# A change to a kernel

A Trainium2 kernel in raw Bass. Each change is traced through the code before it is run; then its result is given, and at the end why.

## The inputs

From the reference program:

~~~python
kernel_name = 'mk_audio_tower_d2_tok_aud1d256_r4_42f6e2'
~~~

The reference program's inputs, by name, type and shape:

~~~text
x: float32 [16, 4096]
L0_attn_Q: float32 [8, 32, 64]
L0_attn_K: float32 [8, 32, 64]
L0_attn_VO: float32 [8, 64, 64]
L0_ffn_gate_w: float32 [64, 16]
L0_ffn_gate_b: float32 [16]
L0_ffn_w1: float32 [16, 64, 128]
L0_ffn_b1: float32 [16, 128]
L0_ffn_w2: float32 [16, 128, 64]
L0_ffn_b2: float32 [16, 64]
L0_ffn_gamma: float32 [64]
L0_ffn_beta: float32 [64]
L1_attn_Wqk: float32 [128, 64]
L1_attn_Wv: float32 [64, 64]
L1_attn_Wpos: float32 [8, 3]
L1_attn_bpos: float32 [8]
L1_attn_Wproj: float32 [64, 64]
L1_attn_bproj: float32 [64]
L1_attn_gating: float32 [8]
L1_ffn_router_w: float32 [8, 64]
L1_ffn_w1: float32 [8, 64, 64]
L1_ffn_b1: float32 [8, 64]
L1_ffn_w2: float32 [8, 64, 64]
L1_ffn_b2: float32 [8, 64]
~~~

## The kernel

This version passes the check below. Parts that the changes do not touch are left out, as marked.

~~~python
from contextlib import ExitStack
import numpy as np
import concourse.bass as bass
from concourse import mybir
ALU = mybir.AluOpType
ACT = mybir.ActivationFunctionType
AX = mybir.AxisListType
F32 = mybir.dt.float32
F32R = mybir.dt.float32r
BF16 = mybir.dt.bfloat16
U32 = mybir.dt.uint32
P = 128
B, SIG = 16, 4096
UP = 4
WIN = 64
NW = 255
HOP = WIN // UP
TAPS = 5
REACH = HOP + TAPS - 1
NB = WIN // 2 + 1
D = WIN
# ... lines 22 to 27 left out
NT = 2 * B
H = 8
PAIRS = H // 2
UNITS = B * PAIRS
CH = 8
# ... lines 33 to 41 stand in the diff
def bc(ap, shape):
    return ap.broadcast_to(shape)
def span(start, n):
    return slice(start, start + n) if isinstance(start, int) else bass.ds(start, n)
class Chain:
    def __init__(self, eng, sem):
        self.eng, self.sem, self.n, self.base = eng, sem, 0, 0
    def __call__(self, ins):
        self.n += 1
        ins.then_inc(self.sem, 1)
        self.eng.wait_ge(self.sem, self.base + self.n)
# ... lines 53 to 60 left out
def tower(nc, x, taps, consts, w_raw, gate_b0, w1_01, b1_0, w2_0, b2_0, gamma,
          split_sel, wpos, wproj, bproj, b1_1, w2_1, b2_1, out):
    with ExitStack() as ctx:
        def sb(name, shape, dt=F32):
            return ctx.enter_context(nc.sbuf_tensor(name, shape, dt))
        ps = ctx.enter_context(nc.psum_tensor("ps", [P, 8, 512], F32))
        res = sb("res", [P, NT, D])
        vall = sb("vall", [P, 2, H, B, D // H])
# ... lines 69 to 71 left out
        cst = sb("cst", [P, consts.shape[1]])
# ... lines 73 to 82 left out
        bprojb = sb("bprojb", [P, D])
# ... lines 84 to 95 left out
        mid = sb("mid", [P, 6 * 1024])
        x2 = big[:, 11264:15872].rearrange("p (t a d) -> p t a d", t=NT + TC, a=2)
        column_rest = [big[:, 6144 + 512 * n:6144 + 512 * n + 512] for n in range(2)]
        o_id = 0
        o_dft = o_id + P
        o_iota = o_dft + P
        o_dist = o_iota + 16
# ... lines 103 to 109 stand in the diff
        held = []
        def sem(name):
            held.append(nc.alloc_semaphore(name))
            return held[-1]
# ... lines 114 to 118 left out
        def chain(eng, name):
            return Chain(eng, sem(name))
        def tokens():
# ... lines 122 to 132 left out
            s_raw, s_pw_in, s_z2 = sem("tok_raw_weights_in"), sem("tok_pos_weights_in"), sem("tok_interp1_rest")
# ... lines 134 to 137 left out
            s_sig, s_tw, s_cst, s_w, s_wz = sem("tok_signal_in"), sem("tok_taps_in"), sem("tok_consts_in"), sem("weights_in"), sem("w_zeroed")
            s_z, s_sq, s_kw = [sem("tok_interp0"), sem("tok_interp1")], sem("tok_window_parts"), sem("tok_kernelled")
            s_tr, s_kT, s_ft, s_pw = sem("tok_turned"), sem("tok_turned_out"), sem("tok_ft"), sem("tok_power")
            s_m2, s_mag, s_arg, s_mask = sem("tok_power_sum"), sem("tok_mag"), sem("tok_arg"), sem("tok_mask")
            s_abs, s_log, s_sm = sem("tok_abs"), sem("tok_log"), sem("tok_small")
            with nc.Block() as block:
# ... lines 144 to 146 left out
                def interpolate(eng, ch, t, first_b, n):
                    ch.eng.wait_ge(s_tw, 16)
                    bs = slice(first_b, first_b + n)
                    shape = [P, n, HOP, UP]
# ... lines 151 to 217 left out
                def _(dve):
# ... lines 219 to 231 left out
                    hi, md, lo = (w64[:, s] for s in range(3))
# ... lines 233 to 296 left out
        class ColumnParts:
# ... lines 298 to 301 left out
            def turn(self, pe, c):
                if c >= 2:
                    pe.wait_ge(self.s_r, c - 1)
                for k in range(TC):
                    last = nc.tensor.transpose(ps[:, c % 2, P * k:P * k + P], x2[:, TC * c + k].rearrange("p a d -> p (a d)"), ident)
                last.then_inc(self.s_tr, 1)
            def high(self, act, c):
                act.wait_ge(self.s_tr, c + 1)
                nc.scalar.activation(self.xa[:, c], ps[:, c % 2], ACT.Copy).then_inc(self.s_hi, 1)
                if not self.copy_on_dve:
                    nc.scalar.activation(self.xb[0:D, c], ps[0:D, c % 2], ACT.Copy).then_inc(self.s_h2, 1)
# ... lines 313 to 315 left out
            def rest(self, dve, c):
# ... lines 317 to 416 left out
            def stats(self, tiles):
                for t in range(self.n):
                    last = nc.vector.bn_stats(self.parts[:, t], tiles[:, t])
                self.link(last)
            def variance(self):
                nc.vector.memset(self.step, 0.0)
                for t in range(self.n):
                    last = nc.vector.bn_aggr(self.both[:, t], self.parts[:, t])
                self.link(last)
                nc.vector.tensor_scalar(self.var, self.both[:, :, 1], EPS, None, ALU.add).then_inc(self.s_var, 1)
            def root(self, pool, i):
                pool.wait_ge(self.s_var, i + 1)
                nc.gpsimd.tensor_tensor(self.rs, self.var, self.nh, ALU.pow).then_inc(self.s_rs, 1)
            def normed(self, out_, tiles, t):
                return nc.vector.tensor_scalar(out_, tiles, self.both[:, t, 0:1], self.rs[:, t:t + 1], ALU.subtract, ALU.mult)
            def scale_twice(self, dve, i, out_, tiles):
                dve.wait_ge(self.s_rs, i + 1)
                for t in range(self.n):
                    last = self.normed(out_[:, t], bc(tiles[:, t].unsqueeze(1), [P, 2, D]), t)
                self.link(last)
# ... lines 437 to 440 left out
        def attention0():
            scale = D ** -0.5
            pos = [0]
            def take(n):
                a = big[:, pos[0]:pos[0] + n]
                pos[0] += n
                assert pos[0] <= 11264
                return a
# ... lines 449 to 471 left out
            norm = TileNorm("L0", link, norm_work, 2)
# ... lines 473 to 477 left out
            with nc.Block() as block:
                @block.tensor
                def _(pe):
                    def project(n, b, par):
                        if n == 0:
                            pe.wait_ge(s_xs, b + 1)
                        if not isinstance(b, int) or b >= 1 or n >= 1:
                            pe.wait_ge(s_out, 4 * b + n)
                        if n == 2 and (not isinstance(b, int) or b >= 2):
                            pe.wait_ge(s_add, b - 1)
                        kinds = ((0, True, False), (0, False, False), (1, False, True))
                        if n < 2:
                            for g in range(2):
                                w = (Q0, K0)[n] + P * g
                                for i, (kind, start, stop) in enumerate(kinds):
                                    last = nc.tensor.matmul(M[:, 256 * g:256 * g + 256], w64[:, i, w:w + P], xs[par][:, kind], start=start, stop=stop)
                        else:
                            c = n - 2
                            for i, (kind, start, stop) in enumerate(kinds):
                                last = nc.tensor.matmul(M, xs[par][:, kind, P * c:P * c + P], w64[:, i, V0:V0 + H * D], start=start, stop=stop)
                        last.then_inc(s_pr, 1)
# ... lines 499 to 505 left out
                    def turn(k):
                        for j in range(2):
                            for c in range(2):
                                for tq in range(2):
                                    last = nc.tensor.transpose(AT[:, j, c, P * tq:P * tq + P], e_sb[k % 2][:, j, tq, P * c:P * c + P], ident)
                        last.then_inc(s_AT, 1)
# ... lines 512 to 515 left out
                    def outputs(k):
                        par, p = at(k)
                        for c in range(2):
                            n = P - c
                            for j in range(2):
                                h = 2 * p + j
                                last = nc.tensor.matmul(O[D * j:D * j + D, par], val[par][0:n, c, D * h:D * h + D], a_sb[k % 2][0:n, j, c],
                                                        start=(p == 0 and c == 0), stop=(p == PAIRS - 1 and c == 1))
                        last.then_inc(s_PV, 1)
                    def slot(j, k, do=("unit", "turn", "pv")):
# ... lines 526 to 569 left out
                def _(act):
# ... lines 571 to 578 left out
                    def slot(j, k, do=("unit",)):
# ... lines 580 to 616 left out
                def _(dve):
# ... lines 618 to 621 left out
                    def slot(j, k, do=("inverse", "copy", "unit")):
# ... lines 623 to 636 left out
                        if p == 2 and (not known or 1 <= b <= B):
                            dve.wait_ge(s_OT, b)
                            rs = res[:, span(2 * (b - 1), 2)]
# ... lines 640 to 661 left out
                    per = 2 * (1 + 2 + 1)
# ... lines 663 to 666 left out
                def _(pool):
                    def fetch(b, par):
                        if not isinstance(b, int) or b >= 2:
                            pool.wait_ge(s_pr, 4 * (b - 1))
                        nc.gpsimd.tensor_copy(xs[par], xab[:, :, b]).then_inc(s_xs, 1)
                    def slot(j, k):
                        U = 2 * PAIRS * j + k
                        par, p = at(k)
                        b = 2 * j + par
                        pool.wait_ge(s_inv, U + 1)
                        nc.gpsimd.tensor_tensor(e_sb[k % 2], e_sb[k % 2], bc(inverse[k % 2].unsqueeze(3), [P, 2, 2, 256]), ALU.mult).then_inc(s_A, 1)
                        if p == 0 and (not isinstance(j, int) or b + 2 <= B):
                            fetch(b + 2, par)
                        if p == 3 and (not isinstance(j, int) or b >= 1):
                            norm.root(pool, b - 1)
                    for b in range(2):
                        fetch(b, b)
                    pool.wait_ge(norm.s_nh, 1)
                    pool.wait_ge(s_pad, 2)
                    for k in range(2 * PAIRS):
                        slot(0, k)
                    with pool.Fori(1, B // 2 - 1) as j:
                        for k in range(2 * PAIRS):
                            slot(j, k)
# ... lines 691 to 702 stand in the diff
        def experts_prep1():
            E = 8
            E3 = 3 * E
            t = "m1_"
            lg = mo[:, 1024:1024 + NT * E].rearrange("p (t e) -> p t e", t=NT)
            v8 = mo[:, 1536:1792].rearrange("p (t e) -> p t e", t=NT)
# ... lines 709 to 714 left out
            s_lg, s_lc = sem(t + "logits"), sem(t + "logits_out")
            s_dv, s_ex, s_c3, s_ctp, s_ct, s_zero = (sem(t + n) for n in ("gap", "gap_exp", "parts", "weights_turned", "weights_ready", "weights_zeroed"))
            s_tr, s_xc = sem(t + "turned"), sem(t + "columns")
            half = NT // 2
            with nc.Block() as block:
# ... lines 720 to 762 left out
                def _(dve):
# ... lines 764 to 780 left out
                    def combine(n):
                        s = slice(half * n, half * n + half)
                        shape = [P, half, E]
                        where = lambda dst, i: nc.vector.tensor_tensor(dst[:, s], bc(iota[:, 0:E].unsqueeze(1), shape), bc(idx[:, s, i].unsqueeze(2), shape), ALU.is_equal)
# ... lines 785 to 812 left out
        def experts1():
# ... lines 814 to 821 left out
            s_ysb, s_yt, s_fin, s_out = (sem(t + n) for n in ("sum_in_sbuf", "sum_turned", "added", "stored"))
            H1, CB, Y, YT = (lambda g, n: ps[:, 2 * g + n]), (lambda n: ps[:, 4 + n]), ps[:, 6], ps[:, 7]
            link = chain(nc.vector, t + "dve")
            with nc.Block() as block:
                @block.tensor
                def _(pe):
# ... lines 828 to 850 left out
                    def turn(c):
                        pe.wait_ge(s_ysb, c + 1)
                        if not isinstance(c, int) or c >= 1:
                            pe.wait_ge(s_fin, c)
                        for k in range(TC):
                            last = nc.tensor.matmul(YT[:, D * k:D * k + D], y_sb[:, P * k:P * k + P], fold[:], start=True, stop=True)
                        last.then_inc(s_yt, 1)
# ... lines 858 to 899 left out
                def _(dve):
                    link.eng = dve
                    def finish(c):
# ... lines 903 to 906 left out
                        nc.vector.tensor_tensor(res[:, tl], res[:, tl], yy, ALU.add).then_inc(s_fin, 1)
# ... lines 908 to 924 left out
                def _(sp):
                    def store(c):
                        sp.wait_ge(s_fin, c + 1)
                        for tq in range(2):
                            n = P - tq
                            src = res[0:n].rearrange("p (b t) d -> p b t d", t=2)
                            sp.dma_start(out[bass.ds(2 * c, 2), P * tq:P * tq + n].rearrange("b w d -> w b d"),
                                         src[:, bass.ds(2 * c, 2), tq]).then_inc(s_out, 16)
                    with sp.Fori(0, CH) as c:
                        store(c)
# ... lines 935 to 980 stand in the diff
                return slice(64 * j, 64 * j + 64)
            with nc.Block() as block:
                @block.tensor
                def _(pe):
                    def project(b, par):
# ... lines 986 to 991 stand in the diff
                    def stack(par, p):
                        for n, out_ in enumerate((QS, KS)):
                            for part in range(3):
                                last = nc.tensor.matmul(out_, selqk[:, 2 * p + n, part], parts[par][:, part], start=(part == 0), stop=(part == 2))
                        last.then_inc(s_st, 1)
                    def scores(k):
                        for j in range(2):
                            for tq in range(2):
                                last = nc.tensor.matmul(S[:, j, tq], qs[k % 4][head(j), P * tq:P * tq + P], ks[k % 4][head(j)], start=True, stop=True)
                        last.then_inc(s_S, 1)
                    def turned_scores(k):
                        for j in range(2):
                            for c in range(2):
                                last = nc.tensor.matmul(T[:, j, c], ks[k % 4][head(j), P * c:P * c + P], qm[k % 2][head(j)], start=True, stop=True)
# ... lines 1006 to 1017 stand in the diff
                        known = isinstance(j, int)
                        par, p = at(k)
                        b = 2 * j + par
                        if "unit" in do:
# ... lines 1022 to 1031 stand in the diff
                            pe.wait_ge(s_q, U + 2)
                            pe.wait_ge(s_k, U + 2)
                            scores(k + 1)
                            if p == 2:
# ... lines 1036 to 1067 stand in the diff
                                pe.wait_ge(s_E, U)
                            turned_scores(k)
                    project(0, 0)
                    pe.wait_ge(s_parts, 1)
                    stack(0, 0)
                    pe.wait_ge(s_q, 1)
                    pe.wait_ge(s_k, 1)
                    stack(0, 1)
                    scores(0)
                    for k in range(2 * PAIRS):
                        slot(0, k)
# ... lines 1079 to 1085 stand in the diff
                    def stack_out(U, k):
                        act.wait_ge(s_st, U + 1)
                        if not isinstance(U, int) or U >= 4:
# ... lines 1089 to 1094 stand in the diff
                        par, p = at(k)
# ... lines 1096 to 1117 stand in the diff
                        for k in range(2 * PAIRS):
                            slot(j, k)
# ... lines 1120 to 1139 stand in the diff
                        if not isinstance(U, int) or U >= 2:
                            dve.wait_ge(s_mtp, U - 1)
                        m = mhl[k % 2].rearrange("p t (j c) -> p t j c", j=2)[:, :, :, ROWS:ROWS + 2]
                        mt = mx.rearrange("p j t -> p t j")
                        link(nc.vector.tensor_copy(m[:, :, :, 0], mt))
                        nc.vector.tensor_tensor(m[:, :, :, 1], mt, m[:, :, :, 0], ALU.subtract).then_inc(s_mhl, 1)
                    def slot(j, k, do=("unit",)):
                        U = 2 * PAIRS * j + k
                        known = isinstance(j, int)
                        par, p = at(k)
                        b = 2 * j + par
                        if "unit" in do:
                            dve.wait_ge(s_mtp, U + 1)
                            if not known or U >= 2:
# ... lines 1154 to 1235 stand in the diff
            TURN_SUM, COLUMNS, LOGITS, WEIGHTS = 1, 0, 2, 6
            pos = [0]
            def take(n, dt=F32):
                a = big[:, pos[0]:pos[0] + n]
                pos[0] += n
                assert pos[0] <= 11264
                return a if dt == F32 else a.bitcast(dt)
# ... lines 1243 to 1247 left out
            yy, new = (take(TC * D).rearrange("p (t d) -> p t d", t=TC) for _ in range(2))
# ... lines 1249 to 1258 left out
            s_h, s_hid, s_cb, s_cbs, s_w2, s_m, s_acc = (sem("e0_" + n) for n in ("hidden", "activated", "weights_spread", "spread_in_sbuf", "second_done", "weighted", "summed"))
            s_yt, s_tot, s_fin = (sem("e0_" + n) for n in ("sum_turned", "sum_read", "added"))
            s_xf, s_tr, s_xc = (sem("e0_" + n) for n in ("x_fetched", "x_turned", "x_columns"))
            s_lg, s_lc, s_dv, s_ex, s_c3, s_ctp, s_ct = (sem("e0_" + n) for n in (
                "logits", "logits_biased", "gap", "gap_exp", "weight_parts", "weights_turned", "weights_ready"))
            s_zero, s_sel, s_selb = sem("e0_zeroed"), sem("e0_selectors_in"), sem("e0_selectors")
            H1, CB, Y, X, R = (lambda e, j: ps[:, 2 * (e % 2) + j]), ps[:, 4], ps[:, 5], ps[:, 6], ps[:, 7]
            link = chain(nc.vector, "e0_dve")
            norm = TileNorm("e0_next", link, norm_work[:, 0:64], TC)
            own = TileNorm("e0_own", link, norm_work[:, 64:128], TC)
            with nc.Block() as block:
# ... lines 1270 to 1390 left out
                def _(dve):
# ... lines 1392 to 1406 left out
                    def combine(c):
                        shape = [P, TC, E]
                        where = lambda dst, i: nc.vector.tensor_tensor(dst, bc(iota.unsqueeze(1), shape), bc(idx[:, :, i].unsqueeze(2), shape), ALU.is_equal)
# ... lines 1410 to 1422 left out
                        def split():
                            link(nc.vector.tensor_copy(c3[:, :, 0], comb))
                            link(nc.vector.tensor_tensor(pick, comb, c3[:, :, 0], ALU.subtract))
                            link(nc.vector.tensor_copy(c3[:, :, 1], pick))
                            nc.vector.tensor_tensor(c3[:, :, 2], pick, c3[:, :, 1], ALU.subtract).then_inc(s_c3, 1)
# ... lines 1428 to 1431 left out
                    def finish(c):
                        tl = span(TC * c, TC)
                        shape = [P, TC, D]
# ... lines 1435 to 1438 left out
                        def stats():
                            own.stats(yy)
                        def scale():
# ... lines 1442 to 1449 left out
                        def add():
# ... lines 1451 to 1494 left out
                def _(pool):
                    def fetch(c):
                        if not isinstance(c, int) or c >= 1:
                            pool.wait_ge(s_tr, c)
                        nc.gpsimd.tensor_copy(xf, x2[:, span(TC * c, TC)].rearrange("p t a d -> p (t a d)")).then_inc(s_xf, 1)
# ... lines 1500 to 1516 left out
                    for n, area in enumerate((c3w, x2[:, NT:NT + TC])):
                        nc.gpsimd.memset(area, 0.0).then_inc(s_zero, 1)
                        pool.wait_ge(s_zero, n + 1)
# ... lines 1520 to 1523 left out
                    pool.wait_ge(norm.s_nh, 1)
# ... lines 1525 to 1537 left out
                    sp.wait_ge(s_sel, 16)
        def attention_prep1():
            posT = big[:, 0:4096].rearrange("p (h c q) -> p h c q", h=H, c=2)
            pvT = [big[:, 4096 + 256 * n:4352 + 256 * n] for n in range(2)]
# ... lines 1542 to 1547 stand in the diff
            with nc.Block() as block:
                @block.tensor
                def _(pe):
                    def pos_turn(h):
# ... lines 1552 to 1557 left out
                    def values(c):
                        pe.wait_ge(cols.s_lo, c + 1)
                        pe.wait_ge(cols.s_h2, c + 1)
# ... lines 1561 to 1586 left out
                    pe.wait_ge(s_ptc, H)
# ... lines 1588 to 1594 left out
                def _(act):
                    nc.scalar.activation(gt, posw[:, 4], ACT.Exp, scale=-1.0).then_inc(s_g, 1)
# ... lines 1597 to 1601 left out
                    for h in range(H):
# ... lines 1603 to 1605 left out
                        nc.scalar.activation(pvT[h % 2], ps[:, 6 + h % 2, 0:256], ACT.Copy).then_inc(s_pvs, 1)
                @block.vector
                def _(dve):
                    link = chain(dve, "a1_dve")
# ... lines 1610 to 1619 stand in the diff
                            dve.wait_ge(s_pt, c + 1)
                            nc.vector.tensor_copy(posT[:, c].rearrange("p c q -> p (c q)"), ps[:, 4 + c % 2]).then_inc(s_ptc, 1)
                        if c >= 3:
                            d = c - 3
# ... lines 1624 to 1628 left out
                    for h in range(H):
                        dve.wait_ge(s_pvt, h + 1)
                        shape = [P, 2, B, D // H]
                        nc.vector.tensor_tensor(posv[:, :, :, 8 * h:8 * h + 8], ps[:, 4 + h % 2, 0:256].rearrange("p (t b d) -> p t b d", t=2, b=B),
                                                bc(pinv[:, :, h].unsqueeze(2).unsqueeze(3), shape), ALU.mult).then_inc(s_pvo, 1)
                @block.gpsimd
# ... lines 1635 to 1644 stand in the diff
        phase(experts0)
        phase(attention_prep1)
        phase(attention1)
        phase(experts_prep1)
        phase(experts1)
def tap_table():
    f = np.float32
    n = (SIG - 1) * UP + 1
    pos = (np.arange(n, dtype=f) / f(n - 1)) * f(SIG - 1)
# ... lines 1654 to 1669 left out
def constant_table():
    f = np.float32
    ident = np.eye(P, dtype=f)
    n, k = np.arange(WIN)[:, None], np.arange(WIN)[None, :]
    ang = 2 * np.pi * n / WIN
    cols = np.where(k < NB, np.cos(ang * k), np.sin(ang * (k - NB + 1)))
    dft = np.zeros((P, P))
    dft[:WIN, :WIN] = dft[WIN:, WIN:] = cols
    iota = np.tile(np.arange(16), (P, 1))
    q = np.arange(P)[:, None, None] + P * np.arange(2)[None, :, None]
    dist = (np.arange(256)[None, None, :] - q).reshape(P, 512)
    sel0 = np.zeros((P, 8, P))
    sel1 = np.zeros((P, 4, 2, 64))
    for part in range(3):
        for e in range(16):
            sel0[16 * part + e, e // 2, 64 * (e % 2):64 * (e % 2) + 64] = 1
        for e in range(8):
            sel1[8 * part + e, e // 2, e % 2] = 1
# ... lines 1688 to 1694 stand in the diff
    for p in range(PAIRS):
        for n, takes in enumerate((Q_PART, K_PART)):
            for j in range(2):
# ... lines 1698 to 1735 left out
~~~

## The check

Each version is built for the chip and then run in the instruction-level simulator with its race detector on. The run must end, and the outputs must be finite and agree with the reference within bounds. A version can fail by a data race, a semaphore race, a deadlock, NaN or inf, wrong values, a read of memory that it has not written, or a refusal by the build. The simulator fills memory that was never written with NaN and refuses most reads of bytes that still belong to an earlier tile.

## Change 1, to the kernel above

~~~diff
--- before.py
+++ after.py
@@ -33,9 +33,7 @@
 TC = NT // CH
 EPS = 1e-5
 ALPHA, BETA = 0.12, 0.9
-VW = D + 1
-OW = D + H
-VS = OW + D // H
+HS = D // H + 1
 ROWS = 6 * (D // H)
 Q_PART = (0, 0, 1, 0, 2, 1)
 K_PART = (0, 1, 0, 2, 0, 1)
@@ -103,7 +101,9 @@
         o_sel0 = o_dist + 2 * 256
         o_sel1 = o_sel0 + 8 * P
         o_neg = o_sel1 + 4 * 2 * 64
+        o_cmp = o_neg + 1
         ident = cst[:, o_id:o_id + P]
+        cmp = cst[:, o_cmp:o_cmp + 4 * HS]
         dft = cst[:, o_dft:o_dft + P]
         iota = cst[:, o_iota:o_iota + 16]
         dist = cst[:, o_dist:o_dist + 512].rearrange("p (t k) -> p t k", t=2)
@@ -691,12 +691,9 @@
                     for k in range(2 * PAIRS):
                         slot(B // 2 - 1, k)
                     norm.root(pool, B - 1)
-        v1flat = [mid[:, 0:1280].rearrange("p (c v) -> p c v", c=2), mid[:, 1280:2560].rearrange("p (c v) -> p c v", c=2)]
-        v1pad = v1flat
-        v1own = [v.rearrange("p c (h s) -> p c h s", h=H) for v in v1flat]
-        posv = mid[:, 2560:2560 + 2048].rearrange("p (t b d) -> p t b d", t=2, b=B)
-        gsum = mid[:, 4608:4624].rearrange("p (t h) -> p t h", t=2)
-        omg = mid[:, 4624:4632]
+        v1 = [mid[:, 512 * n:512 * n + 512].rearrange("p (c h s) -> p c h s", c=2, h=H) for n in range(2)]
+        posv = mid[:, 1024:1024 + 2048].rearrange("p (t b d) -> p t b d", t=2, b=B)
+        omg = mid[:, 5120:5136].rearrange("p (t h) -> p t h", t=2)
         xcol = big[:, 0:4096].rearrange("p (c q) -> p c q", c=CH)
         ct = big[:, 4096:6144].bitcast(BF16).rearrange("p (c q) -> p c q", c=CH)
         mo = big[:, 6144:16384]
@@ -935,46 +932,47 @@
                     sp.wait_ge(s_out, 16 * 2 * CH)
         def attention1():
             scale = (D // H) ** -0.5
+            QUADS = 2
             pos = [0]
             def take(n, dt=F32):
                 a = big[:, pos[0]:pos[0] + n]
                 pos[0] += n
-                assert pos[0] <= 8192
+                assert pos[0] <= 11264
                 return a if dt == F32 else a.bitcast(dt)
             parts = [take(384, BF16).rearrange("p (s q) -> p s q", s=3) for _ in range(2)]
             qs = [take(128, BF16) for _ in range(4)]
             ks = [take(128, BF16) for _ in range(4)]
             qm = [take(128, BF16) for _ in range(2)]
             mhl = [take(128, BF16).rearrange("p (t m) -> p t m", t=2) for _ in range(2)]
-            e_sb = [take(1024).rearrange("p (j c q) -> p j c q", j=2, c=2) for _ in range(2)]
+            e_sb = [take(1024).rearrange("p (j c q) -> p j c q", j=2, c=2) for _ in range(4)]
             xs = [take(256).bitcast(BF16).rearrange("p (k q) -> p k q", k=2) for _ in range(2)]
-            o_sb = [take(256)[0:OW] for _ in range(2)]
-            rest = take(256)
-            work = take(512)
+            o_sb = [take(512).rearrange("p (g q) -> p g q", g=QUADS) for _ in range(2)]
+            rest = [take(256) for _ in range(2)]
+            work = take(320)
             mx = work[:, 0:4].rearrange("p (j t) -> p j t", j=2)
             rinv = work[:, 8:24].rearrange("p (t h) -> p t h", t=2)
             rgate = work[:, 24:40].rearrange("p (t h) -> p t h", t=2)
-            asum = work[:, 40:56].rearrange("p (t h) -> p t h", t=2)
-            hsum = work[:, 64:64 + 2 * D].rearrange("p (t d) -> p t d", t=2)
-            blend = work[:, 192:192 + 2 * D].rearrange("p (t d) -> p t d", t=2)
-            oT_sb = work[:, 320:320 + P]
-            new = [take(128).rearrange("p (t d) -> p t d", t=2) for _ in range(2)]
+            blend = work[:, 64:64 + 2 * D].rearrange("p (t d) -> p t d", t=2)
+            oT_sb = work[:, 192:192 + P]
+            zero = work[:, 40:41]
             S = ps[:, 0:2].rearrange("p j (t k) -> p j t k", t=2)
             T = ps[:, 2:4].rearrange("p j (c q) -> p j c q", c=2)
-            O = ps[:, 4].rearrange("p (b q) -> p b q", b=2)
+            O = ps[:, 4].rearrange("p (g q) -> p g q", g=QUADS)
             QS, KS = ps[:, 5, 0:256], ps[:, 5, 256:512]
             QK, BT = ps[:, 6, 0:256], ps[:, 6, 256:384]
+            Y = ps[:, 6, 384:512].rearrange("p (t d) -> p t d", t=2)
             MT = ps[:, 7, 0:P].bitcast(BF16)
-            OT = ps[:, 7, P:P + 2 * OW].rearrange("p (t d) -> p t d", t=2)
-            Y = ps[:, 7, 288:288 + P].rearrange("p (t d) -> p t d", t=2)
-            s_xs, s_qkp, s_parts, s_st, s_q, s_k = (sem("L1_" + n) for n in ("xs_ready", "qk_projected", "parts_ready", "stacked", "q_in_sbuf", "k_in_sbuf"))
+            OT = ps[:, 7, P:P + 2 * H * HS].rearrange("p (t r) -> p t r", t=2)
+            by_head = OT.rearrange("p t (h s) -> p t h s", h=H)
+            s_xs, s_qkp, s_hi, s_rest, s_md, s_parts = (sem("L1_" + n) for n in ("xs_ready", "qk_projected", "qk_hi", "qk_rest", "qk_mid", "parts_ready"))
+            s_st, s_q, s_k = (sem("L1_" + n) for n in ("stacked", "q_in_sbuf", "k_in_sbuf"))
             s_S, s_mhl, s_mtp, s_qm = (sem("L1_" + n) for n in ("scores", "max_parts", "max_turned", "q_with_max"))
             s_T, s_E, s_v, s_PV, s_O = (sem("L1_" + n) for n in ("turned_scores", "exps", "values_padded", "outputs", "outputs_in_sbuf"))
             s_OT, s_otr, s_bl, s_oTp, s_oT, s_y, s_fin = (sem("L1_" + n) for n in (
                 "outputs_turned", "turned_outputs_read", "blended", "blend_turned", "blend_in_sbuf", "projected", "added"))
             s_zero = sem("L1_max_zeroed")
             link = chain(nc.vector, "L1_dve")
-            norm = TileNorm("L1", link, take(512), 2)
+            norm = TileNorm("L1", link, take(64), 2)
             def at(k):
                 return (k // PAIRS) % 2, k % PAIRS
             def head(j):
@@ -986,6 +984,8 @@
                         pe.wait_ge(s_xs, b + 1)
                         if not isinstance(b, int) or b >= 1:
                             pe.wait_ge(s_parts, b)
+                        if not isinstance(b, int) or b >= 4:
+                            pe.wait_ge(s_fin, b - 3)
                         for n, kind in enumerate((0, 0, 1)):
                             last = nc.tensor.matmul(QK, w64[:, n, QK1], xs[par][:, kind], start=(n == 0), stop=(n == 2))
                         last.then_inc(s_qkp, 1)
@@ -1006,12 +1006,12 @@
                         last.then_inc(s_T, 1)
                     def outputs(k):
                         par, p = at(k)
-                        for j in range(2):
-                            h = 2 * p + j
-                            for c in range(2):
-                                n = P - c
-                                last = nc.tensor.matmul(O[0:OW, par], v1pad[par][0:n, c, OW * h:OW * h + OW], e_sb[k % 2][0:n, j, c],
-                                                        start=(h == 0 and c == 0), stop=(h == H - 1 and c == 1))
+                        g = p // 2
+                        for c in range(2):
+                            n = P - c
+                            for i in range(4):
+                                last = nc.tensor.matmul(O[32 * i:32 * i + 32, g], v1[par][0:n, c, 4 * g + i], e_sb[(k + i // 2) % 4][0:n, i % 2, c],
+                                                        start=(c == 0), stop=(c == 1))
                         last.then_inc(s_PV, 1)
                     def slot(j, k, do=("unit", "pv", "tail")):
                         U = 2 * PAIRS * j + k
@@ -1022,10 +1022,8 @@
                             pe.wait_ge(s_mhl, U + 1)
                             if not known or U >= 1:
                                 pe.wait_ge(s_qm, U)
-                            if p == 3 and (not known or b >= 1):
-                                pe.wait_ge(s_otr, b)
-                            if p == 1 and (not known or b >= 2):
-                                pe.wait_ge(s_fin, b - 1)
+                            if p == 0 and (not known or b >= 2):
+                                pe.wait_ge(s_otr, b - 1)
                             for tq in range(2):
                                 last = nc.tensor.transpose(MT[:, P * tq:P * tq + P], mhl[k % 2][:, tq], ident_b[:])
                             last.then_inc(s_mtp, 1)
@@ -1036,32 +1034,29 @@
                                 pe.wait_ge(s_parts, b + 2)
                             stack(at(k + 2)[0], at(k + 2)[1])
                         if "tail" in do:
-                            if "unit" in do and p in (0, 2) and (not known or b >= (1 if p else 2)):
-                                pe.wait_ge(s_qm, U + 1)
-                            if p == 2 and "unit" not in do:
-                                pe.wait_ge(s_fin, b - 1)
-                            if p == 2 and (not known or b >= 1):
-                                pe.wait_ge(s_O, b)
+                            if p == 0 and "unit" in do:
+                                project(b + 1, (par + 1) % 2)
+                            if p == 2 and (not known or b >= 2):
+                                pe.wait_ge(s_bl, b - 1)
+                                nc.tensor.transpose(BT, blend.rearrange("p t d -> p (t d)"), ident).then_inc(s_oTp, 1)
+                            if p == 3 and (not known or 1 <= b <= B):
+                                if "unit" in do:
+                                    pe.wait_ge(s_qm, U + 1)
+                                pe.wait_ge(s_O, QUADS * b)
                                 for tq in range(2):
-                                    last = nc.tensor.transpose(OT[:, tq], o_sb[(par + 1) % 2][:, P * tq:P * tq + P], ident[0:OW, 0:OW])
+                                    for g in range(QUADS):
+                                        last = nc.tensor.matmul(OT[:, tq, 4 * HS * g:4 * HS * g + 4 * HS], o_sb[(par + 1) % 2][:, g, P * tq:P * tq + P], cmp, start=True, stop=True)
                                 last.then_inc(s_OT, 1)
-                            if p == 3 and (not known or b >= 1):
-                                pe.wait_ge(s_bl, b)
-                                if "unit" in do:
-                                    pe.wait_ge(s_parts, b + 2)
-                                nc.tensor.transpose(BT, blend.rearrange("p t d -> p (t d)"), ident).then_inc(s_oTp, 1)
-                            if p == 0 and (not known or b >= 2):
+                            if p == 3 and (not known or b >= 2):
                                 pe.wait_ge(s_oT, b - 1)
                                 nc.tensor.matmul(Y.rearrange("p t d -> p (t d)"), oT_sb, wps[:], start=True, stop=True).then_inc(s_y, 1)
-                            if p == 0 and "unit" in do:
-                                project(b + 1, (par + 1) % 2)
-                        if "pv" in do and (not known or U >= 2):
+                        if "pv" in do and p % 2 == 1 and (not known or U >= 3):
                             pe.wait_ge(s_E, U - 1)
-                            if p == 2:
+                            if p == 3:
                                 pe.wait_ge(s_v, b + 1)
-                                if not known or b >= 1:
-                                    pe.wait_ge(s_O, b)
-                            outputs(k - 2)
+                            if not known or U >= 5:
+                                pe.wait_ge(s_O, PAIRS * j + (k - 3) // 2)
+                            outputs(k - 3)
                         if "unit" in do:
                             pe.wait_ge(s_qm, U + 1)
                             if not known or U >= 1:
@@ -1079,7 +1074,7 @@
                     with pe.Fori(1, B // 2) as j:
                         for k in range(2 * PAIRS):
                             slot(j, k)
-                    for k in range(5):
+                    for k in range(2 * PAIRS):
                         slot(B // 2, k, ("pv", "tail") if k < 2 else ("tail",))
                 @block.scalar
                 def _(act):
@@ -1089,6 +1084,11 @@
                             act.wait_ge(s_T, U - 3)
                         nc.scalar.activation(qs[k % 4], QS, ACT.Copy).then_inc(s_q, 1)
                         nc.scalar.activation(ks[k % 4], KS, ACT.Identity, bias=cst[:, o_neg:o_neg + 1]).then_inc(s_k, 1)
+                    def high(b, par):
+                        act.wait_ge(s_qkp, b + 1)
+                        if not isinstance(b, int) or b >= 2:
+                            act.wait_ge(s_st, PAIRS * (b - 1))
+                        nc.scalar.activation(parts[par][:, 0], QK, ACT.Copy).then_inc(s_hi, 1)
                     def slot(j, k, do=("unit", "o")):
                         U = 2 * PAIRS * j + k
                         known = isinstance(j, int)
@@ -1096,22 +1096,25 @@
                         b = 2 * j + par
                         if "unit" in do:
                             stack_out(U + 2, k + 2)
-                        if p == 1 and (not known or b >= 1):
-                            act.wait_ge(s_PV, U - 1)
-                            pl = (par + 1) % 2
+                        if p == 0 and "unit" in do:
+                            high(b + 1, (par + 1) % 2)
+                        if p % 2 == 0 and (not known or b >= 1) and "o" in do:
+                            g = p // 2
+                            act.wait_ge(s_PV, QUADS * b - 1 + g)
+                            if g == 0 and (not known or b >= 3):
+                                act.wait_ge(s_OT, b - 2)
+                            nc.scalar.activation(o_sb[(par + 1) % 2][:, g], O[:, g], ACT.Copy).then_inc(s_O, 1)
+                        if p == 2 and (not known or b >= 2):
+                            act.wait_ge(s_oTp, b - 1)
                             if not known or b >= 3:
-                                act.wait_ge(s_OT, b - 2)
-                            nc.scalar.activation(o_sb[pl], O[0:OW, pl], ACT.Copy).then_inc(s_O, 1)
-                        if p == 3 and (not known or b >= 1):
-                            act.wait_ge(s_oTp, b)
-                            if not known or b >= 2:
-                                act.wait_ge(s_y, b - 1)
+                                act.wait_ge(s_y, b - 2)
                             nc.scalar.activation(oT_sb, BT, ACT.Copy).then_inc(s_oT, 1)
                         if "unit" in do:
                             act.wait_ge(s_T, U + 1)
-                            if not known or U >= 2:
-                                act.wait_ge(s_PV, U - 1)
-                            nc.scalar.activation(e_sb[k % 2], T, ACT.Exp, scale=scale).then_inc(s_E, 1)
+                            if not known or U >= 4:
+                                act.wait_ge(s_PV, PAIRS * j + k // 2 - 1)
+                            nc.scalar.activation(e_sb[k % 4], T, ACT.Exp, scale=scale).then_inc(s_E, 1)
+                    high(0, 0)
                     stack_out(0, 0)
                     stack_out(1, 1)
                     for j in range(2):
@@ -1120,20 +1123,16 @@
                     with act.Fori(2, B // 2) as j:
                         for k in range(2 * PAIRS):
                             slot(j, k)
-                    for k in range(4):
-                        slot(B // 2, k, ("o",))
+                    for k in range(2 * PAIRS):
+                        slot(B // 2, k, ("o",) if k < PAIRS else ())
                 @block.vector
                 def _(dve):
                     link.eng = dve
-                    def split(b, par):
-                        dve.wait_ge(s_qkp, b + 1)
+                    def remains(b, par):
+                        dve.wait_ge(s_hi, b + 1)
                         if not isinstance(b, int) or b >= 2:
-                            dve.wait_ge(s_st, PAIRS * (b - 1))
-                        hi, md, lo = (parts[par][:, n] for n in range(3))
-                        link(nc.vector.tensor_copy(hi, QK))
-                        link(nc.vector.tensor_tensor(rest, QK, hi, ALU.subtract))
-                        link(nc.vector.tensor_copy(md, rest))
-                        nc.vector.tensor_tensor(lo, rest, md, ALU.subtract).then_inc(s_parts, 1)
+                            dve.wait_ge(s_parts, b - 1)
+                        nc.vector.tensor_tensor(rest[par], QK, parts[par][:, 0], ALU.subtract).then_inc(s_rest, 1)
                     def maxima(U, k):
                         dve.wait_ge(s_S, U + 1)
                         link(nc.vector.tensor_reduce(mx, S[:, :, :, 0:NW], AX.X, ALU.max))
@@ -1154,82 +1153,93 @@
                                 dve.wait_ge(s_T, U - 1)
                             nc.vector.tensor_tensor(qm[k % 2], qs[k % 4], MT, ALU.add).then_inc(s_qm, 1)
                             maxima(U + 1, k + 1)
-                        if p == 2 and (not known or 1 <= b <= B):
+                        if p == 0 and "unit" in do:
+                            remains(b + 1, (par + 1) % 2)
+                        if p == 0 and (not known or b >= 3):
+                            norm.stats(res[:, span(2 * (b - 3), 2)])
+                            norm.variance()
+                        if p == 2 and (not known or b >= 3):
+                            norm.scale_twice(dve, b - 3, x2[:, span(2 * (b - 3), 2)], res[:, span(2 * (b - 3), 2)])
+                        if p == 3 and (not known or 1 <= b <= B):
                             dve.wait_ge(s_OT, b)
-                            l = OT[:, :, D:OW]
-                            link(nc.vector.reciprocal(rinv, l))
-                            link(nc.vector.tensor_tensor(rgate, rinv, bc(omg.unsqueeze(1), [P, 2, H]), ALU.mult))
-                            link(nc.vector.tensor_tensor(asum, l, rgate, ALU.mult))
-                            shape = [P, 2, H, D // H]
-                            by_head = lambda a: a.rearrange("p t (h d) -> p t h d", h=H)
+                            link(nc.vector.reciprocal(rinv, by_head[:, :, :, HS - 1]))
+                            link(nc.vector.tensor_tensor(rgate, rinv, omg, ALU.mult))
                             if not known or b >= 2:
                                 dve.wait_ge(s_oTp, b - 1)
-                            nc.vector.tensor_tensor(by_head(blend), by_head(OT[:, :, 0:D]), bc(rgate.unsqueeze(3), shape), ALU.mult).then_inc(s_otr, 1)
-                            link(nc.vector.tensor_tensor(asum, asum, gsum, ALU.add))
-                            link(nc.vector.reciprocal(asum, asum))
-                            dve.wait_ge(s_otr, b)
-                            link(nc.vector.tensor_tensor(blend, blend, posv[:, :, b - 1], ALU.add))
-                            nc.vector.tensor_tensor(by_head(blend), by_head(blend), bc(asum.unsqueeze(3), shape), ALU.mult).then_inc(s_bl, 1)
-                        if p == 0 and (not known or 2 <= b < B + 2):
+                            nc.vector.tensor_tensor(blend.rearrange("p t (h d) -> p t h d", h=H), by_head[:, :, :, 0:HS - 1],
+                                                    bc(rgate.unsqueeze(3), [P, 2, H, D // H]), ALU.mult).then_inc(s_otr, 1)
+                        if p == 3 and (not known or b >= 2):
                             dve.wait_ge(s_y, b - 1)
-                            link(nc.vector.tensor_tensor(hsum, Y, bc(bprojb[:].unsqueeze(1), [P, 2, D]), ALU.add))
                             rs = res[:, span(2 * (b - 2), 2)]
-                            link(nc.vector.tensor_tensor(new[par], rs, hsum, ALU.add))
-                            nc.vector.tensor_tensor(rs, rs, hsum, ALU.add).then_inc(s_fin, 1)
+                            nc.vector.tensor_tensor(rs, rs, Y, ALU.add).then_inc(s_fin, 1)
                             dve.wait_ge(s_fin, b - 1)
-                        if p == 0 and "unit" in do:
-                            split(b + 1, (par + 1) % 2)
-                        if p == 3 and (not known or 2 <= b < B + 2):
-                            norm.stats(new[par])
-                            norm.variance()
-                        if p == 1 and (not known or b >= 3):
-                            norm.scale_twice(dve, b - 3, x2[:, span(2 * (b - 3), 2)], new[1 - par])
                     for n in range(2):
                         nc.vector.memset(mhl[n], 0.0).then_inc(s_zero, 1)
+                    nc.vector.memset(zero, 0.0).then_inc(s_zero, 1)
                     dve.wait_ge(s_zero, 2)
                     norm.start()
-                    split(0, 0)
+                    remains(0, 0)
                     maxima(0, 0)
                     for j in range(2):
                         for k in range(2 * PAIRS):
                             slot(j, k)
-                    per = 2 * (4 * 2 + 6 + 2 + 3 + 2 + 1)
+                    per = 2 * (4 * 2 + 2 + 1 + 2)
                     link.loop(lambda j: [slot(j, k) for k in range(2 * PAIRS)], 2, B // 2, per)
-                    for k in range(10):
+                    for k in range(2 * PAIRS + 3):
                         slot(B // 2 + k // 8, k % 8, ())
                 @block.gpsimd
                 def _(pool):
+                    link_p = chain(pool, "L1_pool")
                     def fetch(b, par):
                         if not isinstance(b, int) or b >= 2:
                             pool.wait_ge(s_qkp, b - 1)
                         nc.gpsimd.tensor_copy(xs[par], xab[:, :, b]).then_inc(s_xs, 1)
+                    def split(b, par):
+                        pool.wait_ge(s_rest, b + 1)
+                        if not isinstance(b, int) or b >= 2:
+                            pool.wait_ge(s_st, PAIRS * (b - 1))
+                        nc.gpsimd.tensor_tensor(parts[par][:, 1], rest[par], bc(zero, [P, 256]), ALU.add).then_inc(s_md, 1)
+                        pool.wait_ge(s_md, b + 1)
+                        nc.gpsimd.tensor_tensor(parts[par][:, 2], rest[par], parts[par][:, 1], ALU.subtract).then_inc(s_parts, 1)
                     def pad(b, par):
                         if not isinstance(b, int) or b >= 2:
-                            pool.wait_ge(s_PV, PAIRS * (b - 1))
+                            pool.wait_ge(s_PV, QUADS * (b - 1))
                         for c in range(2):
-                            last = nc.gpsimd.tensor_copy(v1own[par][:, c, :, 0:D // H],
-                                                         vall[:, c, :, b])
+                            last = nc.gpsimd.tensor_copy(v1[par][:, c, :, 0:HS - 1], vall[:, c, :, b])
                         last.then_inc(s_v, 1)
-                    def turn(b, par):
-                        fetch(b + 2, par)
-                        pad(b, par)
-                        if not isinstance(b, int) or b >= 3:
+                    def add_pos(b):
+                        pool.wait_ge(s_otr, b + 1)
+                        nc.gpsimd.tensor_tensor(blend, blend, posv[:, :, b], ALU.add).then_inc(s_bl, 1)
+                    def slots(b, par):
+                        known = isinstance(b, int)
+                        if not known or b + 1 <= B:
+                            split(b + 1, 1 - par)
+                        if not known or b >= 3:
                             norm.root(pool, b - 3)
+                        if not known or b + 1 < B:
+                            pad(b + 1, 1 - par)
+                        if not known or b + 3 <= B:
+                            fetch(b + 3, 1 - par)
+                        if not known or b >= 1:
+                            add_pos(b - 1)
                     for b in range(2):
                         fetch(b, b)
-                        pad(b, b)
-                    for b in range(2, 4):
-                        fetch(b, b - 2)
+                    pool.wait_ge(s_zero, 3)
+                    split(0, 0)
+                    pad(0, 0)
+                    fetch(2, 0)
                     pool.wait_ge(norm.s_nh, 1)
-                    turn(2, 0)
-                    turn(3, 1)
-                    with pool.Fori(2, B // 2 - 1) as j:
-                        turn(2 * j, 0)
-                        turn(2 * j + 1, 1)
-                    turn(B - 2, 0)
-                    pad(B - 1, 1)
+                    for b in range(4):
+                        slots(b, b % 2)
+                    with pool.Fori(2, B // 2 - 2) as j:
+                        slots(2 * j, 0)
+                        slots(2 * j + 1, 1)
                     for b in range(B - 4, B):
-                        norm.root(pool, b)
+                        slots(b, b % 2)
+                    norm.root(pool, B - 3)
+                    add_pos(B - 1)
+                    norm.root(pool, B - 2)
+                    norm.root(pool, B - 1)
         def experts0():
             E, E3 = 16, 48
             DUOS = E // 2
@@ -1542,6 +1552,7 @@
             st = big[:, 4608:4608 + 64]
             pinv = st[:, 0:16].rearrange("p (t h) -> p t h", t=2)
             gt = st[:, 16:24]
+            gsum = st[:, 32:48].rearrange("p (t h) -> p t h", t=2)
             s_v, s_vo, s_g, s_pt, s_ptc = (sem("a1_" + n) for n in ("values", "values_out", "gate_exp", "pos_turned", "pos_turned_out"))
             s_pv, s_pvs, s_pvt, s_pvo, s_pad = (sem("a1_" + n) for n in ("pos_values", "pos_values_in_sbuf", "pos_values_turned", "pos_values_out", "padded"))
             cols = ColumnParts("a1", *columns, copy_on_dve=True)
@@ -1610,10 +1621,14 @@
                     dve.wait_ge(s_g, 1)
                     link(nc.vector.tensor_scalar(gt, gt, 1.0, None, ALU.add))
                     link(nc.vector.reciprocal(gt, gt))
-                    link(nc.vector.tensor_scalar(omg, gt, -1.0, 1.0, ALU.mult, ALU.add))
+                    link(nc.vector.tensor_scalar(st[:, 24:32], gt, -1.0, 1.0, ALU.mult, ALU.add))
                     link(nc.vector.reciprocal(pinv, psum[:]))
                     link(nc.vector.tensor_tensor(pinv, pinv, bc(gt.unsqueeze(1), [P, 2, H]), ALU.mult))
                     link(nc.vector.tensor_tensor(gsum, psum[:], pinv, ALU.mult))
+                    link(nc.vector.tensor_tensor(gsum, gsum, bc(st[:, 24:32].unsqueeze(1), [P, 2, H]), ALU.add))
+                    link(nc.vector.reciprocal(gsum, gsum))
+                    link(nc.vector.tensor_tensor(pinv, pinv, gsum, ALU.mult))
+                    link(nc.vector.tensor_tensor(omg, gsum, bc(st[:, 24:32].unsqueeze(1), [P, 2, H]), ALU.mult))
                     for c in range(CH + 3):
                         if c < CH:
                             cols.rest(dve, c)
@@ -1635,10 +1650,12 @@
                 def _(pool):
                     link = chain(pool, "a1_pad")
                     for n in range(2):
-                        link(nc.gpsimd.memset(v1flat[n], 0.0))
-                        link(nc.gpsimd.memset(v1flat[n][:, :, D:H * OW:OW + 1], 1.0))
+                        link(nc.gpsimd.memset(v1[n], 0.0))
+                        link(nc.gpsimd.memset(v1[n][:, :, :, HS - 1:HS], 1.0))
                     for c in range(CH):
                         cols.low(pool, c)
+                    pool.wait_ge(cols.s_lo, CH)
+                    link(nc.gpsimd.tensor_tensor(res[:], res[:], bc(bprojb[:].unsqueeze(1), [P, NT, D]), ALU.add))
         phase(tokens)
         phase(attention_prep0)
         phase(attention0)
@@ -1688,7 +1705,11 @@
     neg = np.zeros((P, 1))
     for j in range(2):
         neg[64 * j + ROWS:64 * j + ROWS + 2] = -1
-    return np.concatenate([a.reshape(P, -1).astype(f) for a in (ident, dft, iota, dist, sel0, sel1, neg)], axis=1)
+    cmp = np.zeros((P, 4 * HS))
+    for i in range(4):
+        for s in range(HS):
+            cmp[32 * i + s, HS * i + s] = 1
+    return np.concatenate([a.reshape(P, -1).astype(f) for a in (ident, dft, iota, dist, sel0, sel1, neg, cmp)], axis=1)
 def stack_table():
     hd = D // H
     sel = np.zeros((P, H, 3, P), np.float32)
~~~

### Trace

**1. Hunks in order, no judgement.**
- Constants: `VW`, `OW`, `VS` go; `HS = 9`.
- `cst` gains `cmp`, 36 columns.
- `mid`: `v1` at 0..1023, `posv` at 1024..3071, `omg` `[P,2,8]` at 5120..5135; `gsum` moves to `st`.
- `attention1` buffers: four `e_sb`, `o_sb` per quad, two `rest`, `zero`. `O` stays in bank 4, `Y` moves to bank 6 beside `QK` and `BT`, `OT` stays in bank 7 with `MT`.
- Semaphores: `s_hi`, `s_rest`, `s_md` are new.
- PE: `project` waits `s_fin`; `outputs` covers four heads; the tail is rescheduled and the old waits on `s_fin` go.
- ACT: `high`, per-quad `o_sb` copies, `oT_sb` at p=2.
- DVE: `remains`; norm at p=0 and p=2; blend and residual at p=3.
- Pool: `split`, `add_pos`, a new `slots` order.
- `attention_prep1`: normalisation folded into `pinv` and `omg`; `res` gets `bprojb`.
- `constant_table` gains `cmp`.

**2. Space.** The takes add 768+512+512+256+256 = 2304, then 4096 (`e_sb`) = 6400, 512 = 6912, 1024 = 7936, 512 = 8448, 320 = 8768, 64 = 8832 words. This is under the new assert and below `x2` at 11264. The old assert stopped at 8192; whether anything else lives in 8192..8831 is in lines left out. `TileNorm` with four tiles already fits 64 columns in `experts0`, so two tiles do. In `work`, `zero` (40), `blend` (64..191) and `oT_sb` (192..319) are disjoint.

**3. Arithmetic of the gate.** Before, the result was `(O*omg/l + posv)/(l*omg/l + gsum)`. Since `l/l` is 1, the denominator is `omg + gsum`, now computed in prep and multiplied into `pinv` and `omg`. Every step is linked on DVE. The bias is added to `res` before attention1 and dropped from `Y`. Where `bprojb` is loaded is left out.

**4. Shapes of the outputs.** `v1[par][0:n,c,4*g+i]` is `[n,32]`: eight values, a one at column 8, zeros from the memset. The output `O[32*i:32*i+32,g]` occupies one quadrant, so `start=(c==0)` clears that quadrant of bank 4 only. The g=0 sum is complete before g=1 starts, and clearing bits leaves its data, as the Trainium skill's PSUM page says. All 128 rows are written before ACT copies them. `cmp` maps row 32i+s to column 9i+s, so `OT` holds 2×72 = 144 columns at 128..271 of bank 7. These are legal.

**5. Is bank 4 safe?** Group m is written in PE slot U=2m+3. Its wait `PAIRS * j + (k - 3) // 2` equals m; for k=1, j=1 it is 3, and m=(9-3)/2=3. So the ACT read of group m-1 is complete. ACT waits `QUADS * b - 1 + g`, which is m+1. Closed.

**6. Are the four `e_sb` slots reused safely?** Unit U=8 reuses U=4, whose group is 2; the wait is 4+0-1 = 3 = m+1. U=9 gives 3, and unit 5 is also in group 2. `s_E` at U-1 covers units U-3 and U-2. `(k - 3) % 4` for k=1 is 2, as needed. Closed.

**7. Does the start deadlock?** PE `project(0)`, ACT `high(0,0)`, DVE `remains(0,0)`, then Pool `split(0,0)` after `s_zero` 3, raise `s_parts` to 1, and PE stacks. In slot 0 PE stacks unit 2 before `project(1)`, which lets ACT pass `stack_out(2)` and reach `high(1)`. In a middle trip, PE p=2 needs `s_bl` b-1, from the end of Pool `slots(b-1)`, fed by DVE p=3 of b-1. Pool `pad(b+1)` waits `s_PV` 2b, met in PE slot 4b+1. No cycle.

**8. Link count.** Per b: four maxima of two links, stats and variance two, scale one, reciprocal and gate two: 13. Doubled it is 26, equal to `per`.

**9. Bank 7.** OT is written at p=3 after `s_qm` U+1; the next MT, at p=0, waits `s_otr` b-1, the DVE read of that OT. Closed.

**10. Bank 6 in the body.** `BT` at p=2 follows `s_parts` b+2, hence both `QK` reads. `Y` at p=3 follows `s_oT`, hence the `BT` read. The next `QK` write, `project(b+1)`, waits `s_fin` b-2, hence the `Y` read by DVE. For b=3: `project(4)` waits `s_fin` 1. So only `project` orders the residual read of `Y` before the next bank 6 writes.

**11. Does that hold in the epilogue?** PE runs `slot(B // 2, k, ("pv", "tail") if k < 2 else ("tail",))`, without "unit", and `if p == 0 and "unit" in do: project(...)` is skipped. Writers from k=3:
- k=3, b=16: OT, then `s_oT` 15, then `Y` with `s_y` 15.
- k=6, b=17: `s_bl` 16, then `BT`.
- k=7, b=17: `s_oT` 16, then `Y` again.

DVE at b=16, p=3: blend with `s_otr` 16, then `s_y` 15, then `tensor_tensor(rs, rs, Y, ALU.add)` with `s_fin` 15.

Could another chain order that read before k=7? Back from the PE write: `s_oT` 16 comes from ACT, which waited `s_oTp` 16 and `s_y` 15. `s_oTp` 16 comes from PE after `s_bl` 16. `s_bl` 16 comes from Pool `add_pos(15)`, which waited `s_otr` 16. That increment is on the DVE instruction before the read of `Y`. Pool's `root(13)` waits only an earlier variance. PE waits `s_fin` nowhere after `project(16)`, which asked for 13.

So the second write of `ps[:, 6, 384:512]` and DVE's read of the first are unordered. The `BT` transpose at k=6 is also unordered against that read, in the same bank, which the Trainium skill's PSUM page calls a collision. The removed `if p == 2 and "unit" not in do: pe.wait_ge(s_fin, b - 1)` was a drain-time wait of this kind.

**12. Remaining epilogue.** DVE runs eleven slots: b=16 gives norm 13 and residual 14; b=17 gives norm 14 and residual 15; b=18 gives norm 15. Pool's `root(13)`, `add_pos(15)`, `root(14)`, `root(15)` match. Counts end without a hang.

**13. Weighing.** Sums, shapes and counts agree. The fault is the missing order in the drain: PE's last `Y` (and `BT` before it) against DVE's read of the previous `Y`. DVE will usually be finished by then, so values could come out right, but no semaphore establishes it. The forecast is a reported data race in bank 6 at the end of attention1.

Verdict before the run: it fails with a data race (chance of passing: 17 in 100).

### Result

The version failed with a data race.

~~~text
PsumBankConflict: PSUM bank conflict (core 0): PE WRITE(ps) and the earlier DVE READ(ps) both use PSUM bank 6, partitions 0-31, and nothing orders them: the earlier instruction is DVE instruction #1508 and engine PE is only synchronized with DVE instructions through #1507.
Prior Instruction I-5587 : DVE TensorTensor out=[dt.float32@res_set:R[DVE_tmp_5594][[2048, 128], [1, 128]]] in=[dt.float32@res_set:R[DVE_tmp_5594][[2048, 128], [1, 128]], dt.float32@ps_set+3456:[[4096, 128], [1, 128]]] op=AluOpType.add  update:S[L1_added]++1
Current Instruction I-4780 :  PE Matmult wait:S[L1_blended]>=15 out=[dt.float32@ps_set+3328:[[4096, 128], [1, 128]]] in=[dt.float32@cst_set:[[2357, 128], [1, 128]], dt.float32@big_set+8512:[[16384, 128], [1, 128]]] start_tensor_calc=True stop_tensor_calc=True is_transpose=True tile_size=(128, 128) tile_position=(0, 0)  update:S[L1_blend_turned]++1
~~~

## Trying a fix

Step 11 names the missing order but starts its writers one slot too late. The message's PE write waits `L1_blended` >= 15: the `BT` transpose at epilogue k=2, b=16, at ps+3328. The earlier DVE read at ps+3456 is `Y`, DVE #1508, incrementing `L1_added` in the last loop trip at b=15, p=3. `s_bl` 15 comes through `s_otr` 15, which precedes that read. In the body, `s_parts` b+2 orders it through `remains`; the epilogue has no "unit", and the change dropped its `s_fin` wait. A repair can make PE wait for `s_fin` 14 at b=16 and 15 at b=17, which is `b - 2`. Placed before `BT`, it covers both transposes and the `Y` writes after them; the old `b - 1` would deadlock, because that read needs the next `Y`.

~~~diff
--- before.py
+++ after.py
@@ -1039,4 +1039,6 @@
                             if p == 2 and (not known or b >= 2):
                                 pe.wait_ge(s_bl, b - 1)
+                                if "unit" not in do:
+                                    pe.wait_ge(s_fin, b - 2)
                                 nc.tensor.transpose(BT, blend.rearrange("p t d -> p (t d)"), ident).then_inc(s_oTp, 1)
                             if p == 3 and (not known or 1 <= b <= B):
~~~

At k=2 the wait for 14 is met by DVE's b=15 read, which needs only `s_y` 14. At k=6 the wait for 15 is met after PE's k=3 write of `Y`. Neither closes a cycle, and each later `s_fin` increment depends on a later PE write, so no semaphore race appears. Banks 4 and 7 recount clean in the drain. The remaining risk is a fault in a later phase or in left-out lines, such as another user of `mid`. Chance of passing: 85 in 100.

The patched version passed the check.

The run confirms that PE's wait on `s_fin` `b - 2` closes the bank 6 race and deadlocks nowhere; the patched version was not run on a chip. The patch cures the fault, giving up only drain overlap of PE with the residual add. The forecast's "needs only `s_y` 14" leaves out other waits that DVE passes first in that slot, among them `s_OT` 15 and `s_oTp` 14; both of these are raised by PE work that comes before `s_y` 14.

## Why change 1 failed

The rule is the message's: a TensorE write and a VectorE read of one PSUM bank in the same quadrant of partitions need an order between them, even at different columns. The Trainium skill's PSUM page agrees: the two at once in one bank and quadrant raise an error and spoil the read. A chip is exposed whenever they overlap (not run). Before the change, `if p == 2 and "unit" not in do: pe.wait_ge(s_fin, b - 1)` ordered the drain's read of `Y` before the next `OT`, both then in bank 7. The change moved `Y` into bank 6 beside `BT` and left the drain without such a wait.

The trace in hindsight. The forecast was right. Step 11 decided it: `project` is skipped in the drain, and `s_otr` precedes the read of `Y`.

Step 11's "Writers from k=3" is false: k=2 at b=16 already issues the `BT` transpose. Step 13 repeats the late choice with "PE's last `Y` (and `BT` before it)". The pairs they name at k=6 and k=7 are the same gap one batch later; the patched version closes them with `s_fin` 15. Step 10's "only `project`" holds for the next `QK` write alone: before `BT`, `s_parts` b+2 also orders that read, through `remains`.

Step 2's layout puts `blend` at 8512 (8448+64), which `big_set+8512` confirms. Steps 2 and 3 left points to unprinted lines; the passing run settles them for the simulator.

To carry over. When a wait on a PSUM bank's reader is moved into work that the drain skips, list every drain writer of that bank from its first slot, and check that each is ordered after the last reader, by its own wait or by an earlier one; a semaphore raised one instruction before the read does not cover it.
